# A change to a kernel

A Trainium2 kernel in Tile. Each change is traced through the code before it is run; then its result is given, and at the end why.

## The kernel

This version passes the check below. Parts that the changes do not touch are left out, as marked.

~~~python
import math
from contextlib import ExitStack
import concourse.bass as bass
import concourse.tile as tile
from concourse import mybir
from concourse.masks import make_identity, make_upper_triangular
from concourse._compat import with_exitstack
F32 = mybir.dt.float32
I32 = mybir.dt.int32
U8 = mybir.dt.uint8
AF = mybir.ActivationFunctionType
ALU = mybir.AluOpType
AX = mybir.AxisListType
PSUM = bass.MemoryType.PSUM
DRAM = bass.MemoryType.DRAM
P = 128
EPS = 1e-5
NEG = 1e30
TOP_K = 8
EARLY = 6
ER = 2
CUT = 11
FIXED = (
# ... lines 24 to 28 left out
SPARE = 1024
def most_extra(tokens: int, experts: int) -> int:
    pairs, least = tokens * TOP_K, min(t * q for t, q in FIXED)
    return max(
        min(m * -(-(tokens - least) // P), (pairs - m * least + m * (P - 1)) // P)
        for m in range(1, experts + 1)
    )
@with_exitstack
def kernel_body(
    ctx: ExitStack,
    tc: tile.TileContext,
    x: bass.AP,
# ... lines 41 to 62 left out
):
    nc = tc.nc
    B, S, D = x.shape
    M = cn.shape[1]
    FF = w_up_t.shape[1]
    E, MI, _ = w_dn.shape
    NT = B * S
    NTT = NT // P
    TPB = S // P
    DC = D // P
    MC = M // P
    FC = FF // P
    NX = most_extra(NT, E)
    LS = NT + 272
    IL = -(-(E * LS + P) // SPARE) * SPARE
    XW = D + E
    xf = x.rearrange("b s d -> (b s) d")
    of = out.rearrange("b s d -> (b s) d")
    const = ctx.enter_context(tc.tile_pool(name="const", bufs=1))
    small = ctx.enter_context(tc.tile_pool(name="small", bufs=8))
    layers = ctx.enter_context(ExitStack())
    lay = layers.enter_context(tc.tile_pool(name="lay", bufs=1))
    dram = ctx.enter_context(tc.tile_pool(name="dram", bufs=1, space=DRAM))
    xn_d = dram.tile([NT + SPARE, XW], F32, name="xn_d")
    xa_d = dram.tile([CUT * P + P, XW], F32, name="xa_d")
    acc_d = dram.tile([NT + SPARE, D], F32, name="acc_d")
    il_d = dram.tile([IL, 1], I32, name="il_d")
    xe_d = dram.tile([1, NX], I32, name="xe_d")
    xi_d = dram.tile([P, NX], I32, name="xi_d")
    hot_d = dram.tile([NX, E], F32, name="hot_d")
    ident = const.tile([P, P], F32, name="ident")
    make_identity(nc, ident)
    ones = const.tile([P, P], F32, name="ones")
    nc.vector.memset(ones, 1.0)
    eps_t = const.tile([P, 1], F32, name="eps_t")
    nc.vector.memset(eps_t, EPS)
    x_sb = lay.tile([P, NTT, D], F32, name="x_sb")
    def load_x(b):
        nc.sync.dma_start(
            out=x_sb[:, b * TPB : (b + 1) * TPB, :],
            in_=xf[b * S : (b + 1) * S, :].rearrange("(c p) d -> p c d", p=P),
        )
    def ln_stats(src):
        st = small.tile([P, 6], F32, tag="st", name="st")
        nc.vector.bn_stats(st, src)
        mv = small.tile([P, 2], F32, tag="mv", name="mv")
        nc.vector.bn_aggr(mv, st)
        sd = small.tile([P, 1], F32, tag="sd", name="sd")
        nc.scalar.activation(sd, mv[:, 1:2], AF.Sqrt, bias=eps_t)
        rstd = small.tile([P, 1], F32, tag="rstd", name="rstd")
        nc.vector.reciprocal(rstd, sd)
        nmr = small.tile([P, 1], F32, tag="nmr", name="nmr")
        nc.vector.scalar_tensor_tensor(
            out=nmr, in0=mv[:, 0:1], scalar=-1.0, in1=rstd, op0=ALU.mult, op1=ALU.mult
        )
        return mv[:, 0:1], rstd, nmr
    def normalize(dst, src):
        _, rstd, nmr = ln_stats(src)
        nc.scalar.activation(dst, src, AF.Identity, bias=nmr, scale=rstd)
    def transpose_to(ps_pool, src, dst):
        n = src.shape[1] // P
        ps = ps_pool.tile([P, 512], F32, tag="tr", name="tr")
        for c in range(n):
            nc.tensor.transpose(
                ps[:, c * P : (c + 1) * P], src[:, c * P : (c + 1) * P], ident
            )
        nc.scalar.copy(dst, ps[:, : n * P].rearrange("p (c t) -> p c t", t=P))
    with tc.tile_pool(name="ffw", bufs=1) as ffw, tc.tile_pool(
        name="fwork", bufs=2
    ) as fwork, tc.tile_pool(name="fh", bufs=3) as fh, tc.tile_pool(
        name="xt", bufs=2
    ) as xt_p, tc.tile_pool(name="ps_dn", bufs=1, space=PSUM) as ps_dn, tc.tile_pool(
        name="ps_gu", bufs=3, space=PSUM
    ) as ps_gu, tc.tile_pool(name="ps_t0", bufs=1, space=PSUM) as ps_t0:
        HS, HB = S // 2, TPB // 2
        room = x_sb[:, TPB : 2 * TPB, :]
        hid = x_sb[:, 2 * TPB : 4 * TPB, :].rearrange("p t d -> p (t d)").rearrange(
            "p (f s) -> p f s", s=HS
        )
        ys = [x_sb[:, 3 * TPB + i, :] for i in range(TPB)]
        kp = ffw.tile([1, 1], F32, name="kp")
        nc.scalar.dma_start(out=kp, in_=decay)
        load_x(0)
        def load_cn(dst, b, c0, n):
            nc.sync.dma_start(
                out=dst,
                in_=cn[b, c0 * P : (c0 + n) * P, :].rearrange("(c p) d -> p c d", p=P),
            )
        def load_square(dst, w):
            nc.sync.dma_start(out=dst, in_=w.rearrange("(c p) e -> p c e", p=P))
        cns = [xt_p.tile([P, MC // 2, D], F32, tag="xh", name="xh") for _ in range(2)]
        for h in range(2):
            load_cn(cns[h], 0, h * (MC // 2), MC // 2)
        win0 = xt_p.tile([P, DC, D], F32, tag="xt", name="xt", bufs=1)
        load_square(win0, w_in_t)
        load_square(room, w_out_t)
        wup = ffw.tile([P, DC, FF], F32, name="wup")
        wgt = ffw.tile([P, DC, FF], F32, name="wgt")
        wdn = ffw.tile([P, FC, D], F32, name="wdn")
        for h in range(2):
            cs = bass.ts(h, FC // 2)
            nc.sync.dma_start(
                out=wdn[:, cs, :],
                in_=w_down_t.rearrange("(c p) o -> p c o", p=P)[:, cs, :],
            )
        for q in range(4):
            cols = bass.ts(q, FF // 4)
            for wt, src in ((wgt, w_gate_t), (wup, w_up_t)):
                nc.sync.dma_start(
                    out=wt[:, :, cols], in_=src[:, cols].rearrange("(c p) f -> p c f", p=P)
                )
        beta_t = ffw.tile([P, D], F32, name="beta_t")
        nc.scalar.dma_start(out=beta_t, in_=beta.partition_broadcast(P))
        had = ffw.tile([P, P], F32, name="had")
        nc.scalar.dma_start(out=had, in_=hadamard)
        b_in_c = ffw.tile([P, DC], F32, name="b_in_c")
        nc.scalar.dma_start(out=b_in_c, in_=b_in.rearrange("(c p) -> p c", p=P))
        b_out_t = ffw.tile([P, D], F32, name="b_out_t")
        nc.scalar.dma_start(out=b_out_t, in_=b_out.partition_broadcast(P))
        gamma_t = ffw.tile([P, D], F32, name="gamma_t")
        nc.scalar.dma_start(out=gamma_t, in_=gamma.partition_broadcast(P))
        su_t = ffw.tile([P, D], F32, name="su_t")
        nc.scalar.dma_start(out=su_t, in_=su_ug.partition_broadcast(P))
        sud_t = ffw.tile([P, FC], F32, name="sud_t")
        nc.scalar.dma_start(out=sud_t, in_=su_dp)
        wsu_t = ffw.tile([P, 2 * FC], F32, name="wsu_t")
        nc.scalar.dma_start(out=wsu_t, in_=ws_ug)
        wsd_t = ffw.tile([P, D], F32, name="wsd_t")
        nc.scalar.dma_start(out=wsd_t, in_=ws_dp.partition_broadcast(P))
        def rstd_of(sd):
            rstd = small.tile([P, 1], F32, tag="rstd", name="rstd")
            nc.vector.reciprocal(rstd, sd)
            return rstd
        def stats(src):
            st = small.tile([P, 6], F32, tag="st", name="st")
            nc.vector.bn_stats(st, src)
            mv = small.tile([P, 2], F32, tag="mv", name="mv")
            nc.vector.bn_aggr(mv, st)
            sd = small.tile([P, 1], F32, tag="sd", name="sd")
            nc.scalar.activation(sd, mv[:, 1:2], AF.Sqrt, bias=eps_t)
            return mv, sd
        def scaled(dst, src, mv, sd):
            rstd = rstd_of(sd)
            nmr = small.tile([P, 1], F32, tag="nmr", name="nmr")
            nc.vector.scalar_tensor_tensor(
                out=nmr, in0=mv[:, 0:1], scalar=-1.0, in1=rstd, op0=ALU.mult, op1=ALU.mult
            )
            nc.scalar.activation(dst, src, AF.Identity, bias=nmr, scale=rstd)
        xts, xhs, summ = {}, {}, {}
        def normal_rows(b, ts, ys):
            got = {i: stats(x_sb[:, b * TPB + i, :]) for i in ts}
            for i in ts:
                xt = x_sb[:, b * TPB + i, :]
                scaled(ys[i], xt, *got[i])
                nc.gpsimd.tensor_add(xt, xt, beta_t)
        def rows_of(b, ts, ys):
            xs = {i: x_sb[:, b * TPB + i, :] for i in ts}
            got = {}
            for i in ts:
                nc.vector.tensor_add(ys[i], ys[i], summ[b])
                got[i] = stats(ys[i])
                yield
            for i in ts:
                mv, sd = got[i]
                nc.vector.scalar_tensor_tensor(
                    out=ys[i], in0=ys[i], scalar=mv[:, 0:1], in1=gamma_t,
                    op0=ALU.subtract, op1=ALU.mult,
                )
                nc.vector.scalar_tensor_tensor(
                    out=xs[i], in0=ys[i], scalar=rstd_of(sd), in1=xs[i],
                    op0=ALU.mult, op1=ALU.add,
                )
                got[i] = stats(xs[i])
                yield
            zs = {}
            for i in ts:
                zs[i] = fwork.tile([P, D], F32, tag="z", name="z")
                scaled(zs[i], xs[i], *got[i])
                nc.gpsimd.tensor_mul(zs[i], zs[i], su_t)
            yield
            for i in ts:
                s = fwork.tile([P, D], F32, tag="s", name="s", bufs=1)
                r = fwork.tile([P, D], F32, tag="r", name="r", bufs=1)
                half_transform(zs[i], s, r)
                if b not in xts:
                    xts[b] = xt_p.tile([P, DC, S], F32, tag="xt", name="xt", bufs=1)
                transpose_to(ps_t0, r, xts[b][:, :, i * P : (i + 1) * P])
                yield
        def half_transform(z, s, r):
            zv = z.rearrange("p (h l c) -> p h l c", h=2, l=2)
            sv = s.rearrange("p (h l c) -> p h l c", h=2, l=2)
            nc.vector.tensor_add(sv[:, :, 0, :], zv[:, :, 0, :], zv[:, :, 1, :])
            nc.vector.tensor_sub(sv[:, :, 1, :], zv[:, :, 0, :], zv[:, :, 1, :])
            H = D // 2
            nc.vector.tensor_add(r[:, :H], s[:, :H], s[:, H:])
            nc.vector.tensor_sub(r[:, H:], s[:, :H], s[:, H:])
        def prep_had(b, cols):
            if b not in xhs:
                xhs[b] = xt_p.tile([P, DC, S], F32, tag="xh", name="xh")
            for c in range(DC):
                ps = ps_gu.tile([P, 512], F32, tag="gu", name="gu")
                n = cols.stop - cols.start
                nc.tensor.matmul(ps[:, :n], had, xts[b][:, c, cols], start=True, stop=True)
                nc.scalar.copy(xhs[b][:, c, cols], ps[:, :n])
        def gate_up(b, fc, cols, h):
            n = cols.stop - cols.start
            fs = bass.ts(fc, P)
            g = ps_gu.tile([P, 512], F32, tag="gu", name="gu")
            u = ps_gu.tile([P, 512], F32, tag="gu", name="gu")
            for ps, wt in ((g, wgt), (u, wup)):
                for c in range(DC):
                    nc.tensor.matmul(
                        ps[:, :n], wt[:, c, fs], xhs[b][:, c, cols],
                        start=(c == 0), stop=(c == DC - 1),
                    )
            sg = fh.tile([P, S], F32, tag="sg", name="sg", bufs=2)
            nc.scalar.activation(
                sg[:, :n], g[:, :n], AF.Silu, scale=wsu_t[:, FC + fc : FC + fc + 1]
            )
            nc.vector.scalar_tensor_tensor(
# ... lines 283 to 285 left out
        def accumulators():
            return [
                ps_dn.tile([P, 512], F32, tag=f"dn{i}", name=f"dn{i}") for i in range(TPB)
            ]
        def down(acc, h, fc):
            for i, ps in enumerate(acc):
                nc.tensor.matmul(
                    ps[:, :D], h[:, i * P : (i + 1) * P], wdn[:, fc, :],
                    start=(fc == 0), stop=(fc == FC - 1),
                )
        def finish_rows(b, acc):
            for i, ps in enumerate(acc):
                xt = x_sb[:, b * TPB + i, :]
                y = fwork.tile([P, D], F32, tag="y", name="y")
                nc.vector.tensor_mul(y, ps[:, :D], wsd_t)
                nc.gpsimd.tensor_add(xt, xt, y)
        def prep_summary(b):
            ps = ps_t0.tile([P, 512], F32, tag="tr", name="tr")
            nc.tensor.matmul(ps[:, :D], pick[:, b - 1, :], summary, start=True, stop=True)
            summ[b] = fwork.tile([P, D], F32, tag="summ", name="summ")
            nc.vector.tensor_copy(summ[b], ps[:, :D])
        with tc.manual_schedule(engines={mybir.EngineType.PE, mybir.EngineType.DVE, mybir.EngineType.Activation}):
# ... lines 308 to 311 left out
            while n < M:
# ... lines 313 to 317 left out
                k2 = small.tile([1, 1], F32, tag="k2", name="k2")
# ... lines 319 to 321 left out
            pick = ffw.tile([B - 1, B - 1, P], F32, name="pick")
# ... lines 323 to 326 left out
            wps = ps_t0.tile([P, 512], F32, tag="tr", name="tr")
            for c in range(MC):
                nc.tensor.matmul(
                    wps[:, c : c + 1], wrow[:, c * P : (c + 1) * P], ones[0:1, 0:1],
                    start=True, stop=True,
                )
            wcol = ffw.tile([P, MC], F32, name="wcol")
            nc.vector.tensor_copy(wcol, wps[:, :MC])
            wsum = small.tile([P, 1], F32, tag="wsum", name="wsum")
            nc.vector.reduce_sum(wsum, wcol, AX.X)
            wbps = ps_gu.tile([P, 512], F32, tag="gu", name="gu")
            nc.tensor.matmul(wbps[:, 0:1], ones, wsum, start=True, stop=True)
            wbar = ffw.tile([P, 1], F32, name="wbar")
# ... lines 340 to 342 left out
            nc.vector.tensor_scalar_mul(sud_t, sud_t, 1.0 / math.sqrt(FF))
            nc.vector.tensor_mul(wsu_t[:, :FC], wsu_t[:, :FC], sud_t)
            def states_of(csum, wt, nb):
                ps = ps_gu.tile([P, 512], F32, tag="gu", name="gu")
# ... lines 347 to 352 left out
                st = small.tile([P, DC, nb], F32, tag=f"st{nb}", name="stt", bufs=1)
# ... lines 354 to 357 left out
                )
                return st
            cps = ps_t0.tile([P, 512], F32, tag="tr", name="tr")
            for c in range(DC):
                for m in range(MC):
                    nc.tensor.matmul(
                        cps[:, c : c + 1],
                        cns[m // (MC // 2)][:, m % (MC // 2), c * P : (c + 1) * P],
                        wcol[:, m : m + 1], start=(m == 0), stop=(m == MC - 1),
                    )
            csum = small.tile([P, DC, 1], F32, tag="csum", name="csum", bufs=1)
            nc.vector.tensor_copy(csum, cps[:, :DC].unsqueeze(2))
            st0 = states_of(csum, win0, 1)
            stb = fwork.tile([P, DC, P], F32, tag="z", name="z")
            nc.vector.tensor_copy(stb, st0.to_broadcast([P, DC, P]))
            sps = ps_t0.tile([P, 512], F32, tag="tr", name="tr")
            for c in range(DC):
                nc.tensor.matmul(
                    sps[:, :D], stb[:, c, :], room[:, c, :], start=(c == 0), stop=(c == DC - 1)
                )
            summ[0] = fwork.tile([P, D], F32, tag="summ", name="summ")
            nc.vector.tensor_add(summ[0], sps[:, :D], b_out_t)
            def fold(cs):
                for c in cs:
                    ps = ps_gu.tile([P, 512], F32, tag="gu", name="gu")
                    nc.tensor.matmul(ps[:, :D], had, wdn[:, c, :], start=True, stop=True)
                    nc.scalar.copy(wdn[:, c, :], ps[:, :D])
            first = rows_of(0, range(HB), ys)
            for cs in (range(4), range(4, 8), range(8, 12), range(12, 14), range(14, FC)):
                next(first)
                fold(cs)
            for _ in first:
                pass
            prep_had(0, slice(0, HS))
            def across(q, engine, t):
                W = D // 4
                a, t = wdn[:, :, bass.ts(q, W)], t.rearrange("p (c w) -> p c w", w=W)
                bit = 1
                while bit < FC:
                    av = a.rearrange("p (h l r) o -> p h l r o", l=2, r=bit)
                    tv = t.rearrange("p (h l r) o -> p h l r o", l=2, r=bit)
                    engine.tensor_add(tv[:, :, 0], av[:, :, 0], av[:, :, 1])
                    engine.tensor_sub(tv[:, :, 1], av[:, :, 0], av[:, :, 1])
                    yield
                    a, t = t, a
                    bit *= 2
            summary = ffw.tile([B - 1, D], F32, name="summary")
            def other_summaries():
                cps = ps_t0.tile([P, 512], F32, tag="tr", name="tr")
                for b in range(1, B):
                    acc = fwork.tile([P, D], F32, tag="y", name="y")
                    for c0 in range(0, MC, 2):
                        part = room[:, c0 % 4 : c0 % 4 + 2, :]
                        load_cn(part, b, c0, 2)
                        for c in range(2):
                            w = wcol[:, c0 + c : c0 + c + 1]
                            if c0 + c == 0:
                                nc.vector.tensor_scalar_mul(acc, part[:, c, :], w)
                            else:
                                nc.vector.scalar_tensor_tensor(
                                    out=acc, in0=part[:, c, :], scalar=w, in1=acc,
                                    op0=ALU.mult, op1=ALU.add,
                                )
                        yield
                    for c in range(DC):
                        j = c * (B - 1) + b - 1
                        nc.tensor.matmul(
                            cps[:, j : j + 1], acc[:, c * P : (c + 1) * P], ones[:, 0:1],
                            start=True, stop=True,
                        )
                load_square(room, w_in_t)
                csum = small.tile([P, DC, B - 1], F32, tag="csum3", name="csum3", bufs=1)
                nc.vector.tensor_copy(
                    csum, cps[:, : DC * (B - 1)].rearrange("p (c b) -> p c b", b=B - 1)
                )
                yield
                yield
                st = states_of(csum, room, B - 1)
                load_square(room, w_out_t)
                yield
                yield
                ps = ps_t0.tile([P, 512], F32, tag="tr", name="tr")
                for c in range(DC):
                    nc.tensor.matmul(
                        ps[: B - 1, :D], st[:, c, :], room[:, c, :],
                        start=(c == 0), stop=(c == DC - 1),
                    )
                nc.vector.tensor_add(summary, ps[: B - 1, :D], b_out_t[: B - 1, :])
                load_x(1)
                yield
                prep_summary(1)
                yield
                y1 = [fwork.tile([P, D], F32, tag="y", name="y") for _ in range(2)] * 2
                for ts in (range(HB), range(HB, TPB)):
                    normal_rows(1, ts, y1)
                    yield
                    yield from rows_of(1, ts, y1)
                prep_had(1, slice(0, S))
            def second_half():
                yield from rows_of(0, range(HB, TPB), ys)
                prep_had(0, slice(HS, S))
                for _ in across(3, nc.gpsimd, room.rearrange("p c d -> p (c d)")):
                    pass
                for q in range(3):
                    t = xt_p.tile([P, DC, S], F32, tag="xh", name="xh")
                    yield from across(q, nc.vector, t.rearrange("p c d -> p (c d)"))
                yield from other_summaries()
            work = second_half()
            for fc in range(FC):
                gate_up(0, fc, slice(0, HS), hid[:, fc, :])
                for _ in range(2 if fc < 4 else 1):
                    next(work)
            acc = accumulators()
            hs = {}
            def down_both(fc):
                down(acc[:HB], hid[:, fc, :], fc)
                down(acc[HB:], hs.pop(fc), fc)
            LATE = 2
            for fc in range(FC):
                if fc % 2 == 0:
                    h = fh.tile([P, S], F32, tag="h", name="h")
                hs[fc] = h[:, bass.ts(fc % 2, HS)]
                gate_up(0, fc, slice(HS, S), hs[fc])
                if fc >= LATE:
# ... lines 482 to 484 left out
            for _ in work:
                pass
            for fc in range(FC - LATE, FC):
                down_both(fc)
            finish_rows(0, acc)
        for b in range(1, B):
# ... lines 491 to 497 left out
            for fc in range(FC):
                h = fh.tile([P, S], F32, tag="h", name="h")
# ... lines 500 to 503 left out
                if more and fc in (1, 7):
                    ts = range(HB) if fc == 1 else range(HB, TPB)
                    y2 = [fwork.tile([P, D], F32, tag="y", name="y") for _ in range(2)] * 2
                    normal_rows(b + 1, ts, y2)
                    steps = rows_of(b + 1, ts, y2)
                next(steps, None)
                next(steps, None)
            down(acc, prev, FC - 1)
            if more:
                prep_had(b + 1, slice(0, S))
            finish_rows(b, acc)
    route_p = ctx.enter_context(tc.tile_pool(name="route", bufs=1, side="right"))
    K = TOP_K
    upper = route_p.tile([P, P], F32, name="upper")
    make_upper_triangular(nc, upper, 1.0, diag=False)
    ie_i = route_p.tile([P, E], I32, name="ie_i")
    nc.gpsimd.iota(ie_i, pattern=[[1, E]], base=0, channel_multiplier=0)
    ie = route_p.tile([P, E], F32, name="ie")
    nc.vector.tensor_copy(ie, ie_i)
    first = route_p.tile([P, E], F32, name="first")
# ... lines 524 to 526 left out
    tok = route_p.tile([P, NTT], I32, name="tok")
    nc.gpsimd.iota(tok, pattern=[[P, NTT]], base=0, channel_multiplier=1)
    base1 = route_p.tile([P, E], F32, name="base1")
    nc.vector.tensor_scalar(
        out=base1, in0=ie, scalar1=float(LS), scalar2=1.0, op0=ALU.mult, op1=ALU.add
    )
    nc.vector.tensor_scalar_add(base1[:, :EARLY], base1[:, :EARLY], float(ER * P))
    early1 = route_p.tile([P, E], F32, name="early1")
    nc.vector.memset(early1, 0.0)
    nc.vector.tensor_copy(early1[:, :EARLY], base1[:, :EARLY])
    xrs = [route_p.tile([P, XW], F32, name=f"xr{i}") for i in range(4)]
    for xr in xrs:
        nc.gpsimd.memset(xr, 0.0)
    for i in range(SPARE // P):
        rows = slice(NT + i * P, NT + (i + 1) * P)
# ... lines 542 to 544 left out
    fill = route_p.tile([IL // SPARE, SPARE], I32, name="fill")
    nc.gpsimd.iota(fill, pattern=[[1, SPARE]], base=NT, channel_multiplier=0)
    nc.sync.dma_start(out=il_d.rearrange("(p f) o -> p (f o)", f=SPARE), in_=fill)
    slots = route_p.tile([P, NTT * K], I32, name="slots")
    cnt = route_p.tile([P, E], F32, name="cnt")
    ew = ctx.enter_context(tc.tile_pool(name="ew", bufs=3, side="right"))
    big = ctx.enter_context(tc.tile_pool(name="big", bufs=4, side="right"))
    def fetch(e):
        gu = ew.tile([P, DC, 2 * MI], F32, tag="gu", name="gu")
        d1 = ew.tile([P, D], F32, tag="d1", name="d1")
        d2 = ew.tile([P, D], F32, tag="d2", name="d2")
        one = bass.ds(e, 1)
        nc.sync.dma_start(out=gu, in_=w_gu[one].rearrange("e p c m -> p (e c) m"))
        nc.sync.dma_start(out=d1, in_=w_dn[one, 0:P, :].rearrange("e p d -> (e p) d"))
        nc.sync.dma_start(out=d2[M2:, :], in_=w_dn[one, P:, :].rearrange("e p d -> (e p) d"))
        return gu, d1, d2
    def gather(xg, src, idx, rows):
        return nc.gpsimd.indirect_dma_start(
            out=xg,
            out_offset=None,
            in_=src[:, :],
            in_offset=bass.IndirectOffsetOnAxis(ap=idx, axis=0),
            bounds_check=rows - 1,
            oob_is_err=False,
        )
    def read_lists(dst, src):
        ins = nc.sync.dma_start(out=dst, in_=src).ins
        for s in scatters:
            tc.add_manual_dep(
                ins, s.name,
                mybir.DependencyInfo(mybir.DependencyClass.Sync, mybir.DependencyReason.DATA),
                reason="lists written",
            )
    scatters = []
    with tc.tile_pool(name="ctx2", bufs=4) as ctx2, tc.tile_pool(
        name="aw", bufs=2
    ) as aw, tc.tile_pool(name="aps_s", bufs=2, space=PSUM) as aps_s, tc.tile_pool(
        name="aps_t", bufs=2, space=PSUM
    ) as aps_t, tc.tile_pool(name="aps_o", bufs=2, space=PSUM) as aps_o:
        router_t = aw.tile([P, DC, E], F32, tag="router", name="router_t", bufs=1)
        nc.sync.dma_start(out=router_t, in_=router.rearrange("(c p) e -> p c e", p=P))
        scale = 1.0 / math.sqrt(D)
        keys, values, biases, valids = {}, {}, {}, {}
        def load_ctx(b):
            pool = (big, ctx2)[b % 2]
            keys[b] = [pool.tile([P, DC, M // 2], F32, tag="big", name="big") for _ in range(2)]
            values[b] = [pool.tile([P, MC // 2, D], F32, tag="big", name="big") for _ in range(2)]
            for h in range(2):
                half = bass.ts(h, M // 2)
                nc.sync.dma_start(
                    out=keys[b][h], in_=ct[b, :, half].rearrange("(c p) m -> p c m", p=P)
                )
            for h in range(2):
                half = bass.ts(h, M // 2)
                nc.sync.dma_start(
                    out=values[b][h], in_=cn[b, half, :].rearrange("(c p) d -> p c d", p=P)
                )
            mrow = aw.tile([P, M], U8, tag="mrow", name="mrow")
            nc.scalar.dma_start(out=mrow, in_=mask[b].partition_broadcast(P))
            biases[b] = aw.tile([P, M], F32, tag="mb", name="mb")
            nc.vector.tensor_scalar(
                out=biases[b], in0=mrow, scalar1=NEG, scalar2=-NEG, op0=ALU.mult, op1=ALU.add
            )
            valids[b] = aw.tile([P, 1], F32, tag="valid", name="valid")
            nc.vector.reduce_max(valids[b], mrow, AX.X)
# ... lines 610 to 612 left out
        def norm_q(t):
            xns[t] = aw.tile([P, D], F32, tag="xq", name="xq")
            normalize(xns[t], x_sb[:, t, :])
        def scores(t):
            b = t // TPB
            qt = aw.tile([P, DC, P], F32, tag="qt", name="qt")
            transpose_to(aps_t, xns.pop(t), qt)
            ps = aps_s.tile([P, M], F32, tag="sc", name="sc")
            for h in range(2):
                for c in range(DC):
                    nc.tensor.matmul(
                        ps[:, bass.ts(h, M // 2)], qt[:, c, :], keys[b][h][:, c, :],
                        start=(c == 0), stop=(c == DC - 1),
                    )
            s = aw.tile([P, M], F32, tag="s", name="s", bufs=3)
# ... lines 628 to 630 left out
            nmx = small.tile([P, 1], F32, tag="nmx", name="nmx")
            nc.vector.tensor_reduce(nmx, s, AX.X, ALU.max, negate=True)
            den = small.tile([P, 1], F32, tag="den", name="den")
            nc.scalar.activation(s, s, AF.Exp, bias=nmx, accum_out=den)
            rinv = small.tile([P, 1], F32, tag="rinv", name="rinv")
# ... lines 636 to 638 left out
        def readout(t):
            b = t // TPB
            s, rinv = probs.pop(t)
            pt = aw.tile([P, MC, P], F32, tag="pt", name="pt")
            for h in range(2):
                transpose_to(
                    aps_t, s[:, bass.ts(h, M // 2)], pt[:, bass.ts(h, MC // 2), :]
                )
            ps = aps_o.tile([P, 512], F32, tag="o", name="o")
            for c in range(MC):
                nc.tensor.matmul(
                    ps[:, :D], pt[:, c, :], values[b][c // (MC // 2)][:, c % (MC // 2), :],
                    start=(c == 0), stop=(c == MC - 1),
                )
            xt = x_sb[:, t, :]
            nc.vector.scalar_tensor_tensor(
                out=xt, in0=ps[:, :D], scalar=rinv, in1=xt, op0=ALU.mult, op1=ALU.add
            )
            nc.sync.dma_start(out=acc_d[t * P : (t + 1) * P, :], in_=xt)
            xr = xrs[t % len(xrs)]
            normalize(xr[:, :D], xt)
        def choose(t):
            xr = xrs[t % len(xrs)]
            rt = aw.tile([P, DC, P], F32, tag="rt", name="rt")
            transpose_to(aps_t, xr[:, :D], rt)
            ps = aps_o.tile([P, 512], F32, tag="o", name="o")
# ... lines 665 to 668 left out
            lg = aw.tile([P, E], F32, tag="lg", name="lg")
            nc.vector.tensor_copy(lg, ps[:, :E])
            top = small.tile([P, K], F32, tag="top", name="top")
            nc.vector.max(top, lg)
            nmx = small.tile([P, 1], F32, tag="nmt", name="nmt")
            nc.vector.tensor_scalar_mul(nmx, top[:, 0:1], -1.0)
            ex = aw.tile([P, E], F32, tag="ex", name="ex")
            nc.scalar.activation(ex, lg, AF.Exp, bias=nmx)
            sel = aw.tile([P, E], F32, tag="sel", name="sel", bufs=3)
            nc.vector.match_replace(sel, top, lg, -3.0e38)
            nc.vector.tensor_single_scalar(sel, sel, -2.9e38, ALU.is_lt)
            den = small.tile([P, 1], F32, tag="dent", name="dent")
# ... lines 681 to 689 left out
        def place_rows(t):
            nonlocal run
            sel = chosen.pop(t)
            ps = aps_o.tile([P, 512], F32, tag="o", name="o")
            nc.tensor.matmul(ps[:, :E], upper, sel, start=True, stop=False)
            nc.tensor.matmul(ps[:, :E], ones, run, start=False, stop=True)
            nxt = aw.tile([P, E], F32, tag="run", name="run")
            nc.vector.tensor_add(nxt, run, sel)
            run = nxt
            val = aw.tile([P, E], F32, tag="val", name="val")
            nc.vector.tensor_mul(val, ps[:, :E], sel)
            slot1 = small.tile([P, K], F32, tag="slot1", name="slot1")
            nc.vector.max(slot1, val)
            nc.vector.tensor_scalar_add(slots[:, t * K : (t + 1) * K], slot1, -1.0)
            for k in range(K):
                j = t * K + k
                ins = nc.gpsimd.indirect_dma_start(
                    out=il_d[:, :],
                    out_offset=bass.IndirectOffsetOnAxis(ap=slots[:, j : j + 1], axis=0),
# ... lines 709 to 717 left out
        def start_early():
            nonlocal run
            ps = aps_o.tile([P, 512], F32, tag="o", name="o")
            nc.tensor.matmul(ps[:, :E], ones, run, start=True, stop=True)
            nxt = aw.tile([P, E], F32, tag="run", name="run")
            nc.vector.tensor_tensor(nxt, ps[:, :E], early1, ALU.max)
            run = aw.tile([P, E], F32, tag="run", name="run")
            nc.vector.tensor_scalar_mul(run, nxt, 1.0 / P)
            ids = route_p.tile([P, EARLY, ER], I32, name="ids")
            read_lists(
                ids,
                il_d[: EARLY * LS, :]
                .rearrange("(e n) o -> e n o", n=LS)[:, : ER * P, :]
                .rearrange("e (p c) o -> p e (c o)", c=ER),
            )
            near = route_p.tile([P, EARLY, ER], I32, name="near")
            nc.vector.tensor_scalar_min(near, ids, float(CUT * P))
            early.extend((ids[:, e, :], near[:, e, :]) for e in range(EARLY))
        def early_rows(e):
            xg = big.tile([P, ER, XW], F32, tag="big", name="big")
            for c in range(ER):
                gather(xg[:, c, :], xa_d, early[e][1][:, c : c + 1], CUT * P + P)
            early_xg[e] = xg
        load_ctx(0)
        for step in range(NTT + 4):
# ... lines 743 to 756 left out
            if step - 4 == CUT:
                with tc.issue_after(scatters[-1]):
                    for e in range(4):
                        early_rows(e)
        ps = aps_o.tile([P, 512], F32, tag="o", name="o")
# ... lines 762 to 765 left out
    TM = max(t for t, _ in FIXED)
    with tc.tile_pool(name="er", bufs=3, reuse_waits="tile") as er, tc.tile_pool(
        name="ei", bufs=2, reuse_waits="tile"
    ) as ei, tc.tile_pool(
        name="eps_g", bufs=2, space=PSUM, reuse_waits="tile"
    ) as eps_g, tc.tile_pool(
        name="eps_t", bufs=2, space=PSUM, reuse_waits="tile"
    ) as eps_t, tc.tile_pool(
        name="eps_d", bufs=4, space=PSUM, reuse_waits="tile"
    ) as eps_d, tc.tile_pool(name="rw", bufs=1, reuse_waits="tile") as rw:
        square = [P, E, E]
        def outer(v):
            return v.unsqueeze(2).to_broadcast(square)
        def inner(v):
            return v.unsqueeze(1).to_broadcast(square)
        key = rw.tile([P, E], F32, name="key")
        nc.vector.scalar_tensor_tensor(
            out=key, in0=cnt, scalar=float(E), in1=ie, op0=ALU.mult, op1=ALU.subtract
        )
        sq = rw.tile(square, F32, name="sq")
        nc.vector.tensor_tensor(sq, inner(key), outer(key), ALU.is_gt)
        rank = rw.tile([P, E], F32, name="rank")
        nc.vector.reduce_sum(rank, sq, AX.X)
        hot = rw.tile(square, F32, name="hot")
        nc.vector.tensor_tensor(hot, inner(rank), outer(ie), ALU.is_equal)
        def by_rank(name, v, dtype=F32, scale=1.0, shift=0.0):
            nc.vector.tensor_mul(sq, hot, inner(v))
            f = rw.tile([P, E], F32, name=f"{name}_f")
            nc.vector.reduce_sum(f, sq, AX.X)
            if dtype == F32:
                return f
            i = rw.tile([P, E], dtype, name=name)
            nc.vector.tensor_scalar_add(i, f, shift)
            return i
        order_i = by_rank("order", ie, I32)
        start_i = by_rank("start", base1, I32, shift=-1.0)
        def number(tile_, r, top):
            reg = nc.sync.alloc_register(f"r{tile_.name}{r}")
            tc.keep_in_program_order(
                nc.sync.load(reg, tile_[0:1, r : r + 1], bass_reorder=False)
            )
            return nc.sync.snap(reg, donate=True, min_val=0, max_val=top)
        def copy(i, dst, ps):
            if i % 2:
                nc.vector.tensor_copy(dst, ps)
            else:
                nc.scalar.copy(dst, ps)
        def turn(xg, t0, nt, q):
            xgt = ei.tile([P, DC, 512], F32, tag="xgt", name="xgt")
            for c in range(DC):
                ps = eps_t.tile([P, 512], F32, tag="tr", name="tr")
                for h in range(nt):
                    nc.tensor.transpose(
                        ps[:, h * q : (h + 1) * q],
                        xg[:q, t0 + h, c * P : (c + 1) * P],
                        ident[:q, :q],
                    )
                copy(c, xgt[:, c, : nt * q], ps[:, : nt * q])
            return xgt
        def gate_up(gu, xgt, nt, q):
            n = nt * q
            h1 = ei.tile([P, 512], F32, tag="h1", name="h1")
            h2 = ei.tile([P, 512], F32, tag="h2", name="h2")
            sg = ei.tile([P, 512], F32, tag="sg", name="sg")
            ps = []
            for k in range(3):
                p = eps_g.tile([P, 512], F32, tag="g", name="g")
# ... lines 833 to 841 left out
                else:
                    s2 = ei.tile([P, 512], F32, tag="s2", name="s2")
                    nc.scalar.activation(s2[M2:, :n], p[:M2, :n], AF.Silu)
                    for o in range(min(2, nt)):
                        def odd(v):
                            return v.rearrange("p (t q) -> p t q", q=q)[:, o::2, :]
# ... lines 848 to 852 left out
        def down(h1, h2, nt, q, d1, d2):
            ps = [eps_d.tile([P, 512], F32, tag="dn", name="dn") for _ in range(nt)]
            for i, p in enumerate(ps):
                nc.tensor.matmul(p[:q, :D], h1[:, bass.ts(i, q)], d1, start=True, stop=False)
            for i, p in enumerate(ps):
                half = LOW if i % 2 else UP
                nc.tensor.matmul(
                    p[:q, :D], h2[half, bass.ts(i, q)], d2[half, :], start=False, stop=True
                )
            return ps
        def finish(i, ps, y, weight):
            if i % 2:
                nc.vector.tensor_scalar_mul(y, ps, weight)
            else:
                nc.scalar.activation(y, ps, AF.Copy, scale=weight)
        adds = [[]]
        def add_rows(y, idx):
# ... lines 870 to 882 left out
            if len(adds) > 1:
                for s in adds[-2]:
                    tc.add_manual_dep(
# ... lines 886 to 892 left out
        UP, LOW = slice(M2, P), slice(0, M2)
        def weights_of(xg, one, nt, q):
            w8 = er.tile([P, TM, E], F32, tag="w8", name="w8", bufs=1)
            w = er.tile([P, TM], F32, tag="w", name="w")
            nc.vector.tensor_mul(
                w8[:q, :nt, :], xg[:q, :nt, D:], one[:q].unsqueeze(1).to_broadcast([q, nt, E])
            )
            nc.vector.reduce_sum(w[:q, :nt], w8[:q, :nt, :], AX.X)
            return w
        class Early:
            nt, q = ER, P
            def __init__(self, e):
                self.e = e
            def load_list(self):
                pass
            def load_rows(self):
                if self.e not in early_xg:
                    early_rows(self.e)
                self.xg, self.ids = early_xg[self.e], early[self.e][0]
            def load_weights(self):
                self.wt = fetch(self.e)
            def weights(self):
                return self.xg[:, :, D + self.e]
        class Fixed:
            def __init__(self, r, nt, q):
                self.r, self.nt, self.q = r, nt, q
            def load_list(self):
                nt, q = self.nt, self.q
                at = number(start_i, self.r, (E - 1) * LS)
                self.ids = er.tile([P, TM], I32, tag="ids", name="ids", bufs=8)
                read_lists(
                    self.ids[:q, :nt],
                    il_d[bass.ds(at, nt * q), :].rearrange("(p c) o -> p (c o)", c=nt),
                )
            def load_rows(self):
                nt, q = self.nt, self.q
                self.xg = er.tile([P, TM, XW], F32, tag="xg", name="xg")
                for c in range(nt):
                    gather(self.xg[:q, c, :], xn_d, self.ids[:q, c : c + 1], NT + SPARE)
            def load_weights(self):
                self.wt = fetch(number(order_i, self.r, E - 1))
            def weights(self):
                return weights_of(self.xg, hot[:, self.r, :], self.nt, self.q)
        def turned(x, t0, nt):
            return turn(x.xg, t0, nt, x.q)
        def output(x, t0, nt, h1, h2, w):
            q = x.q
            ps = down(h1, h2, nt, q, x.wt[1], x.wt[2])
            y = er.tile([P, 4, D], F32, tag="y", name="y")
            for i in range(nt):
                finish(i, ps[i][:q, :D], y[:q, i, :], w[:q, t0 + i : t0 + i + 1])
            for i in range(nt):
                add_rows(y[:q, i, :], x.ids[:q, t0 + i : t0 + i + 1])
# ... lines 946 to 953 left out
        for k in range(len(work)):
            r = k - EARLY
            rows_at[max(-1, k - 3 if 0 <= r < 3 else k - 2)].append(k)
        def start(k):
            for j in ((0, 1) if k < 0 else (k + 2,)):
                if j < len(work):
                    work[j].load_weights()
            if 0 < k + LISTS < len(work):
                work[k + LISTS].load_list()
            for j in rows_at[k]:
                work[j].load_rows()
        LISTS = 4
        start(-1)
        xgt = turned(work[0], *parts[0][1:])
        for i, (k, t0, nt) in enumerate(parts):
# ... lines 969 to 975 left out
            h1, h2, mul = hs
            with tc.issue_after(mul):
                if t0 == 0:
                    w = x.weights()
# ... lines 980 to 984 left out
        most = rw.tile([P, E], F32, name="most")
        for r, (nt, q) in enumerate(FIXED):
            nc.gpsimd.memset(most[:, r : r + 1], float(nt * q))
        n_f = rw.tile([P, E], F32, name="n_f")
        nc.vector.tensor_sub(n_f, by_rank("rows", cnt), most)
        n_i = rw.tile([P, E], I32, name="n_i")
# ... lines 991 to 995 left out
        nx_f = rw.tile([P, 1], F32, name="nx_f")
        nc.vector.reduce_sum(nx_f, n_f, AX.X)
        nx_i = rw.tile([1, 1], I32, name="nx_i")
        nc.vector.tensor_copy(nx_i, nx_f[0:1])
        nx = nc.values_load(nx_i[0:1, 0:1], min_val=0, max_val=NX)
        with tc.If(nx > 0):
            xe_i, xi = rw.tile([1, NX], I32, name="xe_i"), rw.tile([P, NX], I32, name="xi")
            with tc.tile_pool(name="rx", bufs=1) as rx:
                ends, step = n_f, 1
                while step < E:
                    nxt = rx.tile([P, E], F32, name=f"ends{step}")
# ... lines 1007 to 1009 left out
                ix_i = rx.tile([P, NX], I32, name="ix_i")
                nc.gpsimd.iota(ix_i, pattern=[[1, NX]], base=0, channel_multiplier=0)
                ix = rx.tile([P, NX], F32, name="ix")
                nc.vector.tensor_copy(ix, ix_i)
                pi = rx.tile([P, 1], I32, name="pi")
                nc.gpsimd.iota(pi, pattern=[[0, 1]], base=0, channel_multiplier=1)
                pf = rx.tile([P, 1], F32, name="pf")
                nc.vector.tensor_copy(pf, pi)
                order_f = rx.tile([P, E], F32, name="order_f")
                nc.vector.tensor_copy(order_f, order_i)
                first_r = rx.tile([P, E], F32, name="first_r")
                nc.vector.tensor_copy(first_r, start_i)
                nc.vector.tensor_add(first_r, first_r, most)
                ex = rx.tile([P, NX], F32, name="ex")
                at = rx.tile([P, NX], F32, name="at")
                row = rx.tile([P, NX], F32, name="row")
                for n0 in range(0, NX, 64):
                    ns = slice(n0, min(n0 + 64, NX))
                    shape = [P, ns.stop - n0, E]
                    def by_tile(v):
                        return v[:, ns].unsqueeze(2).to_broadcast(shape)
                    def by_expert(v):
                        return v.unsqueeze(1).to_broadcast(shape)
                    tab = big.tile(shape, F32, tag="big", name="big")
                    one = big.tile(shape, F32, tag="big", name="big")
                    nc.vector.tensor_tensor(tab, by_tile(ix), by_expert(ends), ALU.is_ge)
                    nc.vector.reduce_sum(ex[:, ns], tab, AX.X)
                    nc.vector.tensor_mul(tab, tab, by_expert(n_f))
                    nc.vector.reduce_sum(at[:, ns], tab, AX.X)
                    nc.vector.tensor_tensor(one, by_tile(ex), by_expert(ie), ALU.is_equal)
                    nc.vector.tensor_mul(tab, one, by_expert(first_r))
                    nc.vector.reduce_sum(row[:, ns], tab, AX.X)
                    nc.vector.tensor_mul(tab, one, by_expert(order_f))
                    nc.vector.reduce_sum(ex[:, ns], tab, AX.X)
                    nc.vector.tensor_tensor(one, by_tile(ex), by_expert(ie), ALU.is_equal)
                    nc.sync.dma_start(
                        out=hot_d[ns, :].rearrange("(o n) e -> o n e", o=1), in_=one[0:1]
                    )
                nc.vector.tensor_sub(at, ix, at)
# ... lines 1049 to 1055 left out
            with tc.For_i(0, nx, 1) as i:
                one = bass.ds(i, 1)
                e_t = er.tile([1, 1], I32, tag="e_t", name="e_t", bufs=1)
                nc.sync.dma_start(out=e_t, in_=xe_d[:, one])
                row = er.tile([P, 1], I32, tag="row", name="row", bufs=1)
                nc.sync.dma_start(out=row, in_=xi_d[:, one])
                hot_t = er.tile([P, E], F32, tag="hot", name="hot", bufs=1)
                nc.sync.dma_start(
                    out=hot_t, in_=hot_d[one, :].rearrange("o e -> (o e)").partition_broadcast(P)
                )
                ids = er.tile([P, 1], I32, tag="ids1", name="ids1", bufs=1)
# ... lines 1067 to 1070 left out
                x.xg = er.tile([P, TM, XW], F32, tag="xg", name="xg")
                gather(x.xg[:, 0, :], xn_d, ids, NT + SPARE)
                hs = gate_up(x.wt[0], turned(x, 0, 1), 1, P)
                output(x, 0, 1, *hs[:2], weights_of(x.xg, hot_t, 1, P))
                adds.append([])
    nc.sync.dma_start(
# ... lines 1077 to 1079 left out
_OUTS = [((4, 512, 512), "float32")]
def _laid_out(inputs):
    import numpy as np
    a = {k: np.asarray(v) for k, v in inputs.items()}
    def cols(v):
        return v.reshape(-1, P).T
    gp, up = a["L1_ffn_gate_proj"], a["L1_ffn_up_proj"]
    e, d, _ = gp.shape
    gu = np.concatenate([gp[:, :, :P], up[:, :, :P], gp[:, :, P:], up[:, :, P:]], axis=2)
    gu = gu.reshape(e, d // P, P, -1).transpose(0, 2, 1, 3)
# ... lines 1090 to 1115 left out
    }
    return {k: np.ascontiguousarray(v) for k, v in laid.items()}
def kernel(**inputs):
    import numpy as _np
# ... lines 1120 to 1123 left out
    for name, a in _laid_out(inputs).items():
        arrays[f"in_{name}_dram"] = a
        args.append(
            nc.dram_tensor(
# ... lines 1128 to 1130 left out
    for i, (shape, dtype) in enumerate(_OUTS):
        dt = mybir.dt.from_np(_np.dtype(dtype))
        args.append(nc.dram_tensor(f"out_{i}_dram", shape, dt, kind="ExternalOutput").ap())
# ... lines 1134 to 1139 left out
~~~

## The check

Each version is built for the chip and then run in the instruction-level simulator with its race detector on. The run must end, and the outputs must be finite and agree with the reference within bounds. A version can fail by a data race, a semaphore race, a deadlock, NaN or inf, wrong values, a read of memory that it has not written, or a refusal by the build. The simulator fills memory that was never written with NaN and refuses most reads of bytes that still belong to an earlier tile. Tile gives a tile its slot at its first write; tiles of one tag take their slots in the order in which the code first writes them, while other ready work may be reordered; a deadlock over slots is found when the kernel is built.

## Change 1, to the kernel above

~~~diff
--- before.py
+++ after.py
@@ -80,6 +80,7 @@
     of = out.rearrange("b s d -> (b s) d")
     const = ctx.enter_context(tc.tile_pool(name="const", bufs=1))
     small = ctx.enter_context(tc.tile_pool(name="small", bufs=8))
+    big = ctx.enter_context(tc.tile_pool(name="big", bufs=1))
     layers = ctx.enter_context(ExitStack())
     lay = layers.enter_context(tc.tile_pool(name="lay", bufs=1))
     dram = ctx.enter_context(tc.tile_pool(name="dram", bufs=1, space=DRAM))
@@ -130,11 +131,13 @@
     with tc.tile_pool(name="ffw", bufs=1) as ffw, tc.tile_pool(
         name="fwork", bufs=2
     ) as fwork, tc.tile_pool(name="fh", bufs=3) as fh, tc.tile_pool(
-        name="xt", bufs=2
-    ) as xt_p, tc.tile_pool(name="ps_dn", bufs=1, space=PSUM) as ps_dn, tc.tile_pool(
+        name="ps_dn", bufs=1, space=PSUM
+    ) as ps_dn, tc.tile_pool(
         name="ps_gu", bufs=3, space=PSUM
     ) as ps_gu, tc.tile_pool(name="ps_t0", bufs=1, space=PSUM) as ps_t0:
         HS, HB = S // 2, TPB // 2
+        def wide(i, n, w):
+            return big.tile([P, n, w], F32, tag=f"big{i}", name=f"big{i}")
         room = x_sb[:, TPB : 2 * TPB, :]
         hid = x_sb[:, 2 * TPB : 4 * TPB, :].rearrange("p t d -> p (t d)").rearrange(
             "p (f s) -> p f s", s=HS
@@ -150,10 +153,10 @@
             )
         def load_square(dst, w):
             nc.sync.dma_start(out=dst, in_=w.rearrange("(c p) e -> p c e", p=P))
-        cns = [xt_p.tile([P, MC // 2, D], F32, tag="xh", name="xh") for _ in range(2)]
+        cns = [wide(i, MC // 2, D) for i in range(2)]
         for h in range(2):
             load_cn(cns[h], 0, h * (MC // 2), MC // 2)
-        win0 = xt_p.tile([P, DC, D], F32, tag="xt", name="xt", bufs=1)
+        win0 = wide(2, DC, D)
         load_square(win0, w_in_t)
         load_square(room, w_out_t)
         wup = ffw.tile([P, DC, FF], F32, name="wup")
@@ -245,7 +248,7 @@
                 r = fwork.tile([P, D], F32, tag="r", name="r", bufs=1)
                 half_transform(zs[i], s, r)
                 if b not in xts:
-                    xts[b] = xt_p.tile([P, DC, S], F32, tag="xt", name="xt", bufs=1)
+                    xts[b] = wide(2, DC, S)
                 transpose_to(ps_t0, r, xts[b][:, :, i * P : (i + 1) * P])
                 yield
         def half_transform(z, s, r):
@@ -258,7 +261,7 @@
             nc.vector.tensor_sub(r[:, H:], s[:, :H], s[:, H:])
         def prep_had(b, cols):
             if b not in xhs:
-                xhs[b] = xt_p.tile([P, DC, S], F32, tag="xh", name="xh")
+                xhs[b] = wide(b % 2, DC, S)
             for c in range(DC):
                 ps = ps_gu.tile([P, 512], F32, tag="gu", name="gu")
                 n = cols.stop - cols.start
@@ -391,7 +394,7 @@
             prep_had(0, slice(0, HS))
             def across(q, engine, t):
                 W = D // 4
-                a, t = wdn[:, :, bass.ts(q, W)], t.rearrange("p (c w) -> p c w", w=W)
+                a = wdn[:, :, bass.ts(q, W)]
                 bit = 1
                 while bit < FC:
                     av = a.rearrange("p (h l r) o -> p h l r o", l=2, r=bit)
@@ -456,11 +459,11 @@
             def second_half():
                 yield from rows_of(0, range(HB, TPB), ys)
                 prep_had(0, slice(HS, S))
-                for _ in across(3, nc.gpsimd, room.rearrange("p c d -> p (c d)")):
+                for _ in across(3, nc.gpsimd, room.rearrange("p c (l w) -> p (c l) w", l=4)):
                     pass
                 for q in range(3):
-                    t = xt_p.tile([P, DC, S], F32, tag="xh", name="xh")
-                    yield from across(q, nc.vector, t.rearrange("p c d -> p (c d)"))
+                    t = wide(1, FC, D // 4)
+                    yield from across(q, nc.vector, t)
                 yield from other_summaries()
             work = second_half()
             for fc in range(FC):
@@ -547,8 +550,8 @@
     nc.sync.dma_start(out=il_d.rearrange("(p f) o -> p (f o)", f=SPARE), in_=fill)
     slots = route_p.tile([P, NTT * K], I32, name="slots")
     cnt = route_p.tile([P, E], F32, name="cnt")
+    big3 = ctx.enter_context(tc.tile_pool(name="big3", bufs=1, side="right"))
     ew = ctx.enter_context(tc.tile_pool(name="ew", bufs=3, side="right"))
-    big = ctx.enter_context(tc.tile_pool(name="big", bufs=4, side="right"))
     def fetch(e):
         gu = ew.tile([P, DC, 2 * MI], F32, tag="gu", name="gu")
         d1 = ew.tile([P, D], F32, tag="d1", name="d1")
@@ -576,7 +579,7 @@
                 reason="lists written",
             )
     scatters = []
-    with tc.tile_pool(name="ctx2", bufs=4) as ctx2, tc.tile_pool(
+    with tc.tile_pool(name="ctx2", bufs=1) as ctx2, tc.tile_pool(
         name="aw", bufs=2
     ) as aw, tc.tile_pool(name="aps_s", bufs=2, space=PSUM) as aps_s, tc.tile_pool(
         name="aps_t", bufs=2, space=PSUM
@@ -586,9 +589,12 @@
         scale = 1.0 / math.sqrt(D)
         keys, values, biases, valids = {}, {}, {}, {}
         def load_ctx(b):
-            pool = (big, ctx2)[b % 2]
-            keys[b] = [pool.tile([P, DC, M // 2], F32, tag="big", name="big") for _ in range(2)]
-            values[b] = [pool.tile([P, MC // 2, D], F32, tag="big", name="big") for _ in range(2)]
+            def half_of(i, n, w):
+                pool = ctx2 if b % 2 else big3 if i == 3 else big
+                i = (2, 0, 1, 3)[i]
+                return pool.tile([P, n, w], F32, tag=f"big{i}", name=f"big{i}")
+            keys[b] = [half_of(i, DC, M // 2) for i in range(2)]
+            values[b] = [half_of(2 + i, MC // 2, D) for i in range(2)]
             for h in range(2):
                 half = bass.ts(h, M // 2)
                 nc.sync.dma_start(
~~~

### Trace

1. The hunks, in the diff's order.
   - A left pool `big` (bufs=1) opens after `small` and lives for the whole kernel.
   - `xt_p` goes. `wide(i, n, w)` returns tiles of `big` under tags `big0`, `big1`, `big2`.
   - `cns` takes `big0` and `big1`; `win0` takes `big2`.
   - `xts[b]` takes `big2`; `xhs[b]` takes `big{b % 2}`.
   - `across` receives an already shaped `t`; `room` is viewed as `p (c l) w`, and the other temporaries are `wide(1, FC, D // 4)`.
   - The right pool `big` with `bufs=4` is deleted; a right pool `big3` (bufs=1) appears.
   - `ctx2` goes from bufs=4 to bufs=1. `load_ctx` uses `half_of`, with tags `big2`, `big0`, `big1`, `big3`.

2. Shapes. `_OUTS` gives B=4, S=512, D=512, so NTT=16, TPB=4 and DC=4. The fold ranges and the doubling in `across` fit FC=16. An `xts` or `xhs` tile is 4·512·4 = 8192 bytes per partition. The across temporary is 16·128·4 = 8192 bytes, the same.

3. Does `win0` still hold `big2` when `xts[0]` is first written? `states_of(csum, win0, 1)` reads it before `first = rows_of(0, range(HB), ys)` is traced. Part of `states_of` is left out, but its one call on `win0` precedes, and the later call passes `room`. `xts[1]` is first written in `rows_of(1, ...)`, after `prep_had(0, slice(HS, S))` has read the last of `xts[0]`. Tile orders slot reuse after all accessors, so this closes.

4. `big0` and `big1`. Both `cns` tiles are read by the `cps` matmuls before `prep_had(0, slice(0, HS))` writes `xhs[0]` in `big0`. The three across temporaries pass through `big1` one after another, each finished before the next `wide(1, ...)`. `xhs[1]` is first written at the end of `other_summaries`, after all of them. `xhs[2]` takes `big0` from `xhs[0]`, whose last `gate_up(0, ...)` is earlier. `xhs[3]` takes `big1` when b=2, after `xhs[1]`'s last use at b=1. No tile waits for a successor.

5. Does `across` return its result to `wdn`? Bits 1, 2, 4 and 8 make four passes with `a, t = t, a`. The passes write t, wdn, t, wdn, so the result lands in `wdn`. In the `room` view, c steps 512 and l steps 128, which merges into 16 groups of 128. It equals the old flat view, so values stand.

6. `load_ctx`. For b=0 the four halves go to `big2`, `big0`, `big1` of `big` and `big3` of `big3`: four distinct slots. For b=1 and b=3 they use four tags of `ctx2`. `load_ctx(2)` takes the slots of b=0, as many slots as the old four buffers provided. Every consumer of keys and values names its own tile, so nothing is aliased.

7. Which code still uses the name `big` with tag `big`? Two printed places that the diff does not touch. `early_rows` has `xg = big.tile([P, ER, XW], F32, tag="big", name="big")`. The overflow block has `tab = big.tile(shape, F32, tag="big", name="big")` followed by `one = big.tile(shape, F32, tag="big", name="big")`. The name now resolves to the new pool, where tag `big` has one slot; before, it had four.

8. `early_rows` first. The step with `step - 4 == CUT` calls it four times. Gather 1 waits until `early_xg[0]` is released, that is until its transposes and the `finish` reads of `x.weights()` are done. Is that a cycle? Later scatters can be scheduled ahead of a gather that is not ready, and expert 0's printed consumers do not read expert 1's rows. The middle of the parts loop is left out, so no cycle is proven here; prefetch is lost at least.

9. The overflow loop, first trip, n0=0. `tensor_tensor(tab, by_tile(ix), by_expert(ends), ALU.is_ge)` gives `tab` the only slot. Two reductions and an in-place multiply use it. Then `tensor_tensor(one, by_tile(ex), by_expert(ie), ALU.is_equal)` is the first write of `one` and needs a slot of the same tag.

10. Can `tab` have been released by then? The next lines are `nc.vector.tensor_mul(tab, one, by_expert(first_r))` and `nc.vector.reduce_sum(row[:, ns], tab, AX.X)`, then a second such pair with `order_f`. These are accesses of that same `tab` tile, and its release depends on all its accessors. So `one` waits for the release of `tab`; that release waits for a multiply that reads `one`; the multiply waits for the write of `one`.

11. Could reordering or the runtime condition break this cycle? The multiply needs `one` as data, so no order helps. `tc.If(nx > 0)` decides only at run time, while the body is scheduled at build. One trip suffices, so NX does not matter if it is at least 1. With four slots the same lines held `tab` and `one` together.

12. Space as a rival. In the first phase the printed pools come, in bytes, to: lay 32768, const 1056, small about 3776, `ffw` about 112960, `fwork` 16384, `fh` 10240, and `big` three tags at 24576. That is 201760. Tag `big` adds max(ER·XW·4, 64·E·4), or 8192 if E is 32, making 209952. The Trainium skill's SBUF page gives about 208 KiB usable, or 212992. About 3 KiB remain, while some lines there are left out and E is not printed. A refusal for space is possible, but unproven.

13. Forecast. The FFN and attention reuse closes. The certain fault is the one-slot tag shared by `tab` and `one`, a cycle on every schedule that the build should report as a deadlock. A space refusal ranks second because it rests on unseen sizes. The forecast is a deadlock over slots.

Verdict before the run: it deadlocks (chance of passing: 4 in 100).

### Result

The version deadlocked.

~~~text
DeadlockException: Deadlock detected!
Tile big_9624 (needed by I-9629, InstTensorTensor from kernel.py::1045) is waiting for a slot of tag 'big' (without tag= or offset=, a tile's tag is its name) of pool 'big' (bufs=1); all of that tag's slots are held by big_9623.
If the tiles on a line above must be live at the same time, raise bufs= for their tag or give some of them another tag.
  line 1140, in kernel: with tile.TileContext(nc) as tc:
~~~

## Trying a fix

Steps 9 and 10 found this: `big_9624` is `one`, whose first write at line 1045 waits while `big_9623`, `tab`, holds the single slot. The overflow tiles take tags `big0` and `big1`; `early_rows`, step 8, gets back four rotating slots through `big0` to `big3`.

~~~diff
--- before.py
+++ after.py
@@ -741,5 +741,7 @@
             early.extend((ids[:, e, :], near[:, e, :]) for e in range(EARLY))
         def early_rows(e):
-            xg = big.tile([P, ER, XW], F32, tag="big", name="big")
+            i = e % 4
+            pool = big3 if i == 3 else big
+            xg = pool.tile([P, ER, XW], F32, tag=f"big{i}", name=f"big{i}")
             for c in range(ER):
                 gather(xg[:, c, :], xa_d, early[e][1][:, c : c + 1], CUT * P + P)
@@ -1037,6 +1039,6 @@
                     def by_expert(v):
                         return v.unsqueeze(1).to_broadcast(shape)
-                    tab = big.tile(shape, F32, tag="big", name="big")
-                    one = big.tile(shape, F32, tag="big", name="big")
+                    tab = big.tile(shape, F32, tag="big0", name="big0")
+                    one = big.tile(shape, F32, tag="big1", name="big1")
                     nc.vector.tensor_tensor(tab, by_tile(ix), by_expert(ends), ALU.is_ge)
                     nc.vector.reduce_sum(ex[:, ns], tab, AX.X)
~~~

`tab` and `one` can now be live together, and each trip waits only for the trip before it. Experts 4 and 5 take the slots of experts 0 and 1, as with four buffers. Dropping tag `big` leaves three left slots and one right slot, the former total if E is 32. The remaining risk is a left-out use of the old pool, or a cycle between the early gathers and the context halves of b=2; both look unlikely. Chance of passing: 88 in 100.

The patched version passed the check.

The run confirms that the deadlock is gone; the version was not run on a chip. The patch cures the fault for the check. It gives up part of the overlap of one `n0` trip with the next that four slots allowed: the first write of `one` in a trip now waits for the DMA that reads the `one` of the trip before. "each trip waits only for the trip before it" is too narrow: the first trip waits for the early rows in `big0` and `big1`. The hunk for `early_rows` was not tested alone, so the run does not prove it needed.

## Why change 1 failed

The rule that decides is the check's own: a tile gets its slot at its first write. With it goes Tile's release rule, that the slot comes free only after all accessors of the tile. A second tile of a one-slot tag therefore cannot be first written between two uses of the first when the later use reads the second. Before the change, the `bufs=4` of the right-hand pool `big` protected these lines.

On a chip. The build stops while the instructions are being ordered, so no program exists and nothing reaches a chip.

The trace in hindsight. The forecast was right. Steps 7, 9 and 10 hold and decided it.

The sums of step 12 recount: 201760, then 209952 with 8192 for the extra tag, leaving about 3 KiB. They rest partly on guesses: E is 32 only by assumption, and M is unprinted although it sizes the `cns` tiles. The patched version drops the extra tag.

Step 8's open doubt about `early_rows` is likely settled: the scheduler had already given the slot to `tab`, whose first write comes after those of the early rows in the order of the tag. The loss of prefetch was not measured; the patched version spreads those rows over four slots.

To carry over. When a change rebinds a pool's name or lowers its `bufs`, look up every remaining use of that name and tag, and check whether more tiles of the tag must be live at once than it has slots. With one slot, two are too many, as when the first is written again from the second.
